# A change to a kernel

A Trainium2 kernel in raw Bass. Each change is traced through the code before it is run; then its result is given, and at the end why.

## The inputs

From the reference program:

~~~python
kernel_name = 'mk_adaln_d1_jaxref_r8_b07b06'
~~~

The reference program's inputs, by name, type and shape:

~~~text
L0_attn_x: float32 [4, 1024, 128]
L0_attn_A_log: float32 [128, 16]
L0_attn_B_param: float32 [128, 16]
L0_attn_C_param: float32 [128, 16]
L0_attn_log_dt: float32 [128]
L0_attn_in_w: float32 [256, 128]
L0_attn_in_b: float32 [256]
L0_attn_out_w: float32 [128, 128]
L0_attn_out_b: float32 [128]
L0_attn_ln_g: float32 [128]
L0_attn_ln_b: float32 [128]
L0_ffn_W_proj: float32 [128, 128]
L0_ffn_b_proj: float32 [128]
L0_ffn_W_gate: float32 [128, 8]
L0_ffn_W1: float32 [8, 128, 512]
L0_ffn_b1: float32 [8, 512]
L0_ffn_ln1_g: float32 [8, 512]
L0_ffn_ln1_b: float32 [8, 512]
L0_ffn_W2: float32 [8, 512, 128]
L0_ffn_b2: float32 [8, 128]
L0_ffn_ln_g: float32 [128]
L0_ffn_ln_b: float32 [128]
L0_c: float32 [4, 128]
L0_wmod: float32 [128, 768]
~~~

## The kernel

This version passes the check below. Parts that the changes do not touch are left out, as marked.

~~~python
import concourse.bass as bass
from concourse import mybir
from contextlib import ExitStack
FP32 = mybir.dt.float32
BF16 = mybir.dt.bfloat16
I32 = mybir.dt.int32
ALU = mybir.AluOpType
ACT = mybir.ActivationFunctionType
AX = mybir.AxisListType
P = 128
B, L, D = 4, 1024, 128
NS = 16
IC = L // P
NT = B * IC
HT = IC // 2
N = B * L
E, H = 8, 512
KC = H // P
CAPACITY = int(2.0 * N / E)
MAX_TILES = N // P + E - 1
QD = 32
JQ = P // QD
LN_EPS = 1e-5
LOG_LO = -18.420680743952367
PJ = D + E
HALVES = (slice(0, NT // 2), slice(NT // 2, NT))
OHC = 8
RANGES = ((0, 24), (24, 8))
LAG = 2
DVE_NORMS = 1
SPARE_BANK_UNITS = (5, 7)
RING = 3
AHEAD = 5
XRING = 3 * RING
TRING = 6
INSIDE = (3, 4, 5, 2, 0, 1, 6, 7)
SLOT = {k: INSIDE[k - TRING] if k >= TRING else k for k in INSIDE}
class Steps:
    def __init__(self, eng, sem):
        self.eng, self.sem, self.base, self.n = eng, sem, 0, 0
    def mark(self, ins):
        ins.then_inc(self.sem, 1)
        self.n += 1
        return self.now()
    def now(self):
        return self.base + self.n
    def settle(self, upto=None):
        self.eng.wait_ge(self.sem, self.now() if upto is None else upto)
    def enter(self, i, per):
        self.start, self.per = self.base + self.n, per
        self.base, self.n = self.start + i * per, 0
    def leave(self, rounds):
        assert self.n == self.per, (self.n, self.per)
        self.base, self.n = self.start + rounds * self.per, 0
def adaln_program(nc, x, A_log, B_param, C_param, log_dt, in_w, in_b, out_w, out_b, ln_g, ln_b,
                  W_proj, b_proj, W_gate, W1, b1, ln1_g, ln1_b, W2, b2, f_ln_g, f_ln_b, c, wmod, out):
    k_pad = nc.dram_tensor("k_pad", [D, 2 * P], FP32, kind="Internal").ap()
    la_rows = nc.dram_tensor("la_rows", [D, NS], FP32, kind="Internal").ap()
    rows = nc.dram_tensor("rows", [N, 3 * D], FP32, kind="Internal").ap()
    out_rows = out.rearrange("b l d -> (b l) d")
    ctx = ExitStack()
    with ctx:
        def sb(name, shape, dt=FP32):
            return ctx.enter_context(nc.sbuf_tensor(name, shape, dt))
        def sem(name):
            return ctx.enter_context(nc.semaphore(name))
        X = sb("X", [P, B, IC, D])
        Hh = sb("Hh", [P, B, IC, D])
        U = sb("U", [P, IC, B, D])
        Z = sb("Z", [P, IC, B, D])
        BIG = sb("BIG", [P, TRING * 4 * JQ * P])
        T = BIG[:, :].rearrange("p (s g j r) -> p s g j r", s=TRING, g=4, j=JQ)
# ... lines 73 to 75 left out
        V = sb("V", [P, QD, P])
        Wst = sb("Wst", [P, (D + 1) * NS])
        XF = U[:, :, :, :].rearrange("p a b d -> p (a b) d")
        KN = BIG[:, 0:NS * P].rearrange("p (n l) -> p n l", n=NS)
        NR = sb("NR", [P, IC, D])
        NTt = sb("NTt", [P, IC, P])
        YT2 = V[:, 0:IC, :]
        YS = sb("YS", [P, 2, 4, P])
        St = sb("St", [P, IC, QD, B])
        Stmp = sb("Stmp", [P, QD, B])
        MOD = sb("MOD", [P, 2, B, D])
        misc = sb("misc", [P, 2 * B + E])
        GT2 = YS[:, 1]
        GL = sb("GL", [P, B, D])
        GLB = sb("GLB", [P, B, D])
        GT = GL[:]
        lngb = sb("lngb", [P, 2, D])
# ... lines 93 to 97 left out
        AL = sb("AL", [P, NS])
        BP = sb("BP", [P, NS])
        CP = sb("CP", [P, NS])
        LD = sb("LD", [P, 1])
        EA = sb("EA", [P, NS])
        DT = sb("DT", [P, 1])
        LA32 = sb("LA32", [P, QD])
        CB32 = sb("CB32", [P, QD])
        LAT = sb("LAT", [P, QD])
        CBT = sb("CBT", [P, QD])
        AQ = sb("AQ", [P, QD])
        KP = sb("KP", [P, 2 * P])
# ... lines 110 to 113 left out
        ident = sb("ident", [P, P])
# ... lines 115 to 118 left out
        ones3 = sb("ones3", [3, P], BF16)
# ... lines 120 to 125 left out
        lnbc = sb("lnbc", [P, 1])
        inwT = sb("inwT", [P, 2 * D])
        inwG = sb("inwG", [P, 2 * D])
        outwT = sb("outwT", [P, D])
        wprT = YS[:, 0, 3, :]
        WPG = sb("WPG", [P, PJ])
        WPB = sb("WPB", [P, B, PJ])
        row_in = sb("row_in", [P, 2 * D])
        in_bias = sb("in_bias", [1, 2 * D])
        row_out = sb("row_out", [3, D])
        row_pj = sb("row_pj", [3, PJ])
        row_pb = sb("row_pb", [3, B * PJ])
        part_out = sb("part_out", [3, D], BF16)
        part_pb = sb("part_pb", [3, B * PJ], BF16)
        below = sb("below", [3, 2])
        gb1 = sb("gb1", [QD, 2, P])
        gb1T = sb("gb1T", [P, 2, E, KC])
        b1n = sb("b1n", [QD, P])
        b1r = sb("b1r", [QD, P])
        b1p = sb("b1p", [QD, 3, P], BF16)
        b2n = sb("b2n", [E, P])
        b2r = sb("b2r", [E, P])
        b2p = sb("b2p", [E, 3, P], BF16)
        BR = BIG[0:3, 2 * E * H:2 * E * H + (E * H + E * D) // 2].bitcast(BF16)
        BR1 = BR[:, 0:E * H].rearrange("p (e h) -> p e h", e=E)
        BR2 = BR[:, E * H:E * (H + D)].rearrange("p (e d) -> p e d", e=E)
        st = sb("st", [P, 2, 2, HT, 6])
        mv = sb("mv", [P, 2, 2, HT, 2])
        ve = sb("ve", [P, 2, 2, HT])
        rs = sb("rs", [P, 2, 2, HT])
        nb = sb("nb", [P, 2, HT])
        tick = sb("tick", [P, 8])
        half = sb("half", [P, IC])
        flat_w = Wst[:, 0:D * NS]
        LG = flat_w[:, 0:NT * E].rearrange("p (t e) -> p t e", e=E)
        top = sb("top", [P, NT])
        flat_r = V[:, IC:IC + 12].rearrange("p g r -> p (g r)")
        RA = flat_r[:, 0:NT * E].rearrange("p (t e) -> p t e", e=E)
        def by_expert(slot, k):
            at = NT * E * (1 + slot) + RANGES[k][0] * E
            return flat_r[:, at:at + RANGES[k][1] * E].rearrange("p (e t) -> p e t", e=E)
# ... lines 167 to 187 left out
        OR = flat_s[:, 0:NT * P // 2].bitcast(BF16).rearrange("p (t r) -> p t r", t=NT)
        OT = flat_s[:, NT * P // 2:NT * P // 2 + NT * 3 * MAX_TILES // 2].bitcast(BF16).rearrange(
# ... lines 190 to 200 left out
        NH = flat_v[:, 0:RING * H].rearrange("p (u h) -> p u h", u=RING)
        AT = flat_v[:, RING * H:2 * RING * H].rearrange("p (u k q) -> p u k q", u=RING, k=KC)
        XG = flat_s[:, 0:XRING * 3 * D].rearrange("p (u d) -> p u d", u=XRING)
        XT = flat_v[:, 2 * RING * H + RING * D:2 * RING * (H + D)].rearrange("p (u d) -> p u d", u=RING)
        FO = flat_w[:, NT * E:NT * E + RING * D].rearrange("p (u d) -> p u d", u=RING)
# ... lines 206 to 209 left out
        PS = ctx.enter_context(nc.psum_tensor("PS", [P, 8, 512], FP32))
        MODP = PS[:, 6:8, :].rearrange("p k (a m d) -> p (k a) m d", a=2, m=2)
# ... lines 212 to 218 left out
        s_w = sem("mixer_weights_loaded")
        s_e = sem("expert_vectors_loaded")
        s_bc = sem("final_norm_rows_loaded")
# ... lines 222 to 248 left out
        s_rp = sem("in_bias_product")
        s_rc = sem("in_bias_copied")
        s_msc = sem("small_products_copied")
        s_inw = sem("in_weights_ready")
        s_r1 = sem("small_products")
        s_wge = sem("router_weight_copied")
        s_r2 = sem("projection_bias_products")
        s_r2c = sem("projection_bias_copied")
        s_r2e = sem("projection_bias_ready")
        s_po = sem("out_bias_ready")
        s_gl = sem("final_gates_ready")
        s_b3 = sem("bias_parts_ready")
        s_br = sem("bias_parts_in_rows")
        s_x0 = sem("first_batch_row_loaded")
        s_vx = sem("input_variances_ready")
        s_rx = sem("input_rstds_ready")
        s_vh = sem("modulated_variances_ready")
        s_rh = sem("modulated_rstds_ready")
        s_nb = sem("norm_shifts_ready")
        s_var1 = sem("hidden_variance_ready")
        s_rsd1 = sem("hidden_rstd_ready")
        s_n = sem("norm_rows_ready")
        s_tp = sem("rows_transposed")
        s_nt = sem("transposes_copied")
# ... lines 273 to 276 left out
        s_sbd = [sem(f"block_states_ready{c2}") for c2 in range(2)]
# ... lines 278 to 304 left out
        s_xt = sem("gathered_transpose_copied")
        s_h = sem("hidden_ready")
        s_nh = sem("hidden_normed")
        s_hp = sem("hidden_transposed")
        s_a = sem("gelu_ready")
        s_o = sem("expert_out")
        s_fo = sem("expert_out_scaled")
        s_f = sem("expert_rows_ready")
        s_sc = [sem(f"rows_scattered{u}") for u in range(RING)]
        s_x1 = sem("x1_ready")
        s_nl = sem("last_x1_rows_normed")
        s_x1b = sem("x1_shifted")
        s_dve = sem("dve_steps")
        s_pool = sem("pool_steps")
        def mod_row(b, m):
            return MODP[:, bass.ds(b, 1), m, :].rearrange("p a d -> p (a d)")
        def pb_product(b):
            return PS[0:3, 0, 0:PJ] if b == B - 1 else PS[0:3, 1, 64 + b * PJ:64 + b * PJ + PJ]
        def proj_banks(q):
            at = 2 if q in SPARE_BANK_UNITS else 6
            return PS[:, at:at + 2, :]
        def bc(ap, shape):
            return ap.to_broadcast(shape)
        def row_onehots(c):
            return nc.vector.tensor_tensor(OR[:, OHC * c:OHC * c + OHC], bc(iota_b[:].unsqueeze(1), [P, OHC, P]),
                                     bc(rowb[:, OHC * c:OHC * c + OHC].unsqueeze(2), [P, OHC, P]), ALU.is_equal)
        block = ctx.enter_context(nc.Block())
        @block.sync
        def _(sp):
            with nc.allow_non_contiguous_dma("small vectors"):
                for dst, src in ((AL[:], A_log), (LD[:], log_dt.rearrange("(d a) -> d a", a=1))):
                    sp.dma_start(dst, src).then_inc(s_ssm, 16)
                sp.dma_start(X[:, 0], x[0].rearrange("(i p) d -> p i d", p=P)).then_inc(s_x0, 16)
                for dst, src in ((BP[:], B_param), (CP[:], C_param)):
                    sp.dma_start(dst, src).then_inc(s_bcp, 16)
                for dst, src in ((outw, out_w), (wpr[:], W_proj), (wgt[:], W_gate),
                                 (bpc[:], b_proj.rearrange("(d a) -> d a", a=1)),
                                 (row_out[:], bass.AP(tensor=out_b.tensor, offset=0, ap=[[0, 3], [1, D]])),
                                 (row_pj[:, 0:D], bass.AP(tensor=b_proj.tensor, offset=0, ap=[[0, 3], [1, D]]))):
                    sp.dma_start(dst, src).then_inc(s_w, 16)
                for b in range(1, B):
                    sp.dma_start(X[:, b], x[b].rearrange("(i p) d -> p i d", p=P)).then_inc(s_x, 16)
            sp.wait_ge(s_la, 1)
            sp.dma_start(la_rows, LA32[:, 0:NS]).then_inc(s_ld, 16)
            sp.wait_ge(s_ld, 16)
            sp.dma_start(Wst[:, 0:D * NS],
                         bass.AP(tensor=la_rows.tensor, offset=0, ap=[[0, P], [1, D * NS]])).then_inc(s_lb, 16)
            sp.wait_ge(s_kp, 1)
            sp.dma_start(k_pad, KP[:]).then_inc(s_kd, 16)
            for dst, src in ((gb1[:, 0, :], ln1_g.rearrange("e (k p) -> (e k) p", p=P)),
                             (gb1[:, 1, :], ln1_b.rearrange("e (k p) -> (e k) p", p=P)),
                             (b1n[:], b1.rearrange("e (k p) -> (e k) p", p=P)), (b2n[:], b2)):
                sp.dma_start(dst, src).then_inc(s_e, 16)
            for m, src in enumerate((f_ln_g, f_ln_b)):
                sp.dma_start(lngb[:, m, :], bass.AP(tensor=src.tensor, offset=0, ap=[[0, P], [1, D]])
                             ).then_inc(s_bc, 16)
            def toeplitz(k):
                for j in range(JQ):
                    src = bass.AP(tensor=k_pad.tensor, offset=(QD * j + 4 * k) * 2 * P,
                                  ap=[[1, P], [2 * P, 4], [1, P]])
                    sp.dma_start(T[:, SLOT[k], :, j, :], src).then_inc(s_t[k], 16)
            sp.wait_ge(s_kd, 16)
            for k in INSIDE[:TRING]:
                toeplitz(k)
# ... lines 369 to 379 left out
            for b in range(B):
                sp.dma_start(rows[b * L:(b + 1) * L, 2 * D:3 * D].rearrange("(i p) d -> p i d", p=P),
                             bc(GL[:, b:b + 1, :], [P, IC, D])).then_inc(s_xf, 16)
            for b in range(B):
                for h in range(2):
# ... lines 385 to 387 left out
                    sp.dma_start(rows[at:at + HT * P, D:2 * D].rearrange("(i p) d -> p i d", p=P),
                                 Hh[:, b, i:i + HT]).then_inc(s_xf, 16)
                    sp.dma_start(out[b, i * P:(i + HT) * P].rearrange("(i p) d -> p i d", p=P),
                                 Hh[:, b, i:i + HT]).then_inc(s_pre, 16)
                sp.wait_ge(s_pje, 2 * b + 2)
                sp.dma_start(rows[b * L:(b + 1) * L, 0:D].rearrange("(i p) d -> p i d", p=P),
                             XF[:, b * IC:(b + 1) * IC, :]).then_inc(s_xf, 16)
            sp.wait_ge(s_pre, 16 * 2 * B)
            for u in range(RING):
                sp.wait_ge(s_sc[u], 16 * (MAX_TILES // RING))
        @block.gpsimd
        def _(pool):
            g = nc.gpsimd
            step = Steps(pool, s_pool)
            def count_up(dst, n, base, per, channel):
                return g.iota(dst, pattern=[[per, n]], base=base, channel_multiplier=channel,
                              allow_small_or_imprecise_dtypes=True)
# ... lines 405 to 419 left out
            g.memset(pick[0:1], 1.0)
            g.memset(ones3[:], 1.0).then_inc(s_one, 1)
            pool.wait_ge(s_iota, 1)
            pool.wait_ge(s_one, 1)
            pool.wait_ge(s_la, 2)
            def v_exponents(c):
                n = QD // 4
                g.tensor_tensor(V[:, c * n:c * n + n, :], bc(iota_d1[:].unsqueeze(1), [P, n, P]),
                                bc(LAT[:, c * n:c * n + n].unsqueeze(2), [P, n, P]), ALU.mult).then_inc(s_vl, 1)
            def rstd(w, h, ready, done, count):
                pool.wait_ge(ready, count)
                step.mark(g.tensor_scalar(ve[:, w, h, :], mv[:, w, h, :, 1], LN_EPS, None, ALU.add))
                step.settle()
                g.tensor_tensor(rs[:, w, h, :], ve[:, w, h, :], half[:, 0:HT], ALU.pow).then_inc(done, 1)
            def zero_states(q):
                n = QD // B
                g.memset(SBk[:, n * q:n * q + n].rearrange("p g j m -> p (g j m)"), 0.0).then_inc(s_sbz, 1)
            def norm_step(q, h):
                if q > 2:
                    pool.wait_ge(s_n, q - 2)
                rstd(1, 1 - h, s_vh, s_rh, q)
                rstd(0, 1 - h, s_vx, s_rx, q + 2)
            def kernel_factors(k):
                half_n = slice(8 * k, 8 * k + 8)
                step.mark(g.tensor_tensor(KN[:, half_n], KN[:, half_n],
                                          bc(CB32[:, half_n].unsqueeze(2), [P, 8, P]), ALU.mult))
            def kernel_sum(n):
                step.settle()
                step.mark(g.tensor_tensor(KN[:, 0:n], KN[:, 0:n], KN[:, n:2 * n], ALU.add))
            rstd(0, 0, s_vx, s_rx, 1)
            pool.wait_ge(s_cb, 1)
            pool.wait_ge(s_ke, 1)
            kernel_factors(0)
            rstd(0, 1, s_vx, s_rx, 2)
# ... lines 454 to 460 left out
            step.settle()
            g.tensor_tensor(KP[:, 0:P], KN[:, 0], KN[:, 1], ALU.add).then_inc(s_kp, 1)
            for q in range(4, 2 * B - 1):
                norm_step(q, q % 2)
                v_exponents(q - 4)
            pool.wait_ge(s_n, 5)
            rstd(1, 0, s_vh, s_rh, 2 * B - 1)
            zero_states(0)
            zero_states(1)
            pool.wait_ge(s_n, 6)
            rstd(1, 1, s_vh, s_rh, 2 * B)
            v_exponents(3)
# ... lines 473 to 477 left out
            count_up(erev[:], E, E, -1, 0)
            count_up(k128[:], IC, 0, P, 0)
            count_up(giota[:], MAX_TILES, 0, 1, 0)
            g.memset(one8[:], 1.0)
            for k in range(2):
                step.mark(g.memset(seg[k][:], 1.0))
            step.settle()
            for k in range(2):
                g.memset(seg[k][:, :, 0:1], 0.0)
            g.affine_select(out=lower[:], in_=onesb[:], pattern=[[1, P]], compare_op=ALU.is_gt, fill=0.0,
                            base=0, channel_multiplier=-1).then_inc(s_one, 1)
            pool.wait_ge(s_gl, 1)
            for q in range(2 * B):
                if q >= 2:
                    pool.wait_ge(s_n, 2 * B + q - 1)
                pool.wait_ge(s_vh, 2 * B + q + 1)
                g.tensor_tensor(rs[:, 1, q % 2, :], ve[:, 1, q % 2, :], half[:, 0:HT], ALU.pow).then_inc(s_rh, 1)
                u, i = q // 2, HT * (q % 2)
                pool.wait_ge(s_x1, q + 1)
                if q == 2 * B - 1:
                    pool.wait_ge(s_nl, DVE_NORMS)
                g.tensor_tensor(Hh[:, u, i:i + HT], X[:, u, i:i + HT], bc(GLB[:, u:u + 1, :], [P, HT, D]),
                                ALU.add).then_inc(s_x1b, 1)
            for n, half_t in enumerate(HALVES):
                pool.wait_ge(s_ot, n + 1)
                g.tensor_tensor(OT[:, half_t, 1, :], OT[:, half_t, 0, :],
                                bc(tiota_b[:, half_t].unsqueeze(2), [P, NT // 2, MAX_TILES]),
                                ALU.mult).then_inc(s_ott, 1)
            pool.wait_ge(s_idx, 1)
            pool.wait_ge(s_xf, 16 * 4 * B)
            last_row = pool.alloc_register("last_row")
            pool.reg_mov(last_row, N - 1)
            last_row = pool.snap(last_row, donate=True, min_val=0, max_val=N - 1)
            def gather(t):
                u = t % XRING
                if t >= XRING:
                    pool.wait_ge(s_f, t - XRING + 1)
                pool.indirect_dma_start(out=XG[:, u, :], out_offset=None, in_=rows,
                                        in_offset=bass.IndirectOffsetOnAxis(ap=idgi[:, t:t + 1], axis=0),
                                        bounds_check=last_row, oob_is_err=False).then_inc(s_g[u], 16)
            def scatter(t):
                if t == 0:
                    pool.wait_ge(s_pre, 16 * 2 * B)
                pool.wait_ge(s_f, t + 1)
                pool.indirect_dma_start(out=out_rows, out_offset=bass.IndirectOffsetOnAxis(ap=idsi[:, t:t + 1], axis=0),
                                        in_=FO[:, t % RING, :], in_offset=None,
                                        bounds_check=last_row, oob_is_err=False).then_inc(s_sc[t % RING], 16)
            for t in range(AHEAD):
                gather(t)
            for t in range(MAX_TILES + RING + 1):
                if t < MAX_TILES + RING:
                    pool.wait_ge(s_var1, t + 1)
                    g.tensor_tensor(rs1[:, t % RING, :], ve1[:, t % RING, :], half[:, 0:2],
                                    ALU.pow).then_inc(s_rsd1, 1)
# ... lines 532 to 536 left out
        def _(act):
# ... lines 538 to 542 left out
            with nc.allow_non_contiguous_dma("small vectors"):
                for dst, src in ((lngc[:], ln_g.rearrange("(d a) -> d a", a=1)),
                                 (lnbc[:], ln_b.rearrange("(d a) -> d a", a=1)),
                                 (in_bias[:], in_b.rearrange("(a e) -> a e", a=1))):
                    act.dma_start(dst, src).then_inc(s_w1, 16)
            act.wait_ge(s_ssm, 32)
            a.activation(EA[:], AL[:], ACT.Exp)
# ... lines 550 to 574 left out
            def tiles(buf, b, h):
                return buf[:, bass.ds(b, 1), HT * h:HT * h + HT, :].rearrange("p a i d -> p (a i) d")
            def normed(src, b, h, before, turned, clear):
                q = 2 * b + h
                act.wait_ge(s_nb, before + q + 1)
                if clear:
                    act.wait_ge(turned, q - 1)
                for i in range(HT):
                    last = a.activation(NR[:, HT * h + i, :], tiles(src, b, h)[:, i, :], ACT.Identity,
                                        bias=nb[:, h, i:i + 1], scale=rs[:, 1, h, i:i + 1])
                last.then_inc(s_n, 1)
            def turned(b, h):
                act.wait_ge(s_tp, 2 * b + h + 1)
                a.copy(NTt[:, HT * h:HT * h + HT, :], PS[:, h, :]).then_inc(s_nt, 1)
            def split_uz(b, h):
                act.wait_ge(s_uz, 2 * b + h + 1)
                src = PS[:, 2 + 2 * h:4 + 2 * h, :].rearrange("p k (a c) -> p (k a) c", a=2)
                a.copy(U[:, HT * h:HT * h + HT, bass.ds(b, 1), :].rearrange("p i a d -> p (i a) d"), src[:, :, 0:D])
                a.activation(Z[:, HT * h:HT * h + HT, bass.ds(b, 1), :].rearrange("p i a d -> p (i a) d"),
                             src[:, :, D:2 * D], ACT.Silu).then_inc(s_uze, 1)
            normed(Hh, 0, 0, 0, s_tp, False)
            act.wait_ge(s_lb, 16)
# ... lines 597 to 618 left out
            def block_states(c2):
                act.wait_ge(s_st, c2 + 1)
                half_g = slice(16 * c2, 16 * c2 + 16)
                for j in (2, 3):
                    a.copy(SBk[QD * j:QD * j + QD, half_g, j, :].rearrange("p g (i b) -> p i g b", b=B),
                           St[QD * j:QD * j + QD, :, half_g]).then_inc(s_sbd[c2], 1)
            block_states(0)
            for k in range(8):
# ... lines 627 to 634 left out
            def gated(q):
                h = q % 2
                act.wait_ge(s_tp2, q + 1)
                if q >= 2:
                    act.wait_ge(s_op, q - 1)
                a.copy(YT2[:, HT * h:HT * h + HT, :], PS[:, h, :]).then_inc(s_nt2, 1)
            def projected(q):
                act.wait_ge(s_pj, q + 1)
                src = proj_banks(q).rearrange("p k (a c) -> p (k a) c", a=2)
                a.copy(XF[:, HT * q:HT * q + HT, :], src[:, :, 0:D])
                a.copy(LG[:, HT * q:HT * q + HT, :], src[:, :, D:PJ]).then_inc(s_pje, 1)
            def turned2(q):
                h = q % 2
                act.wait_ge(s_tp3, q + 1)
                a.copy(NTt[:, HT * h:HT * h + HT, :], PS[:, 4 + h, :]).then_inc(s_nt3, 1)
# ... lines 650 to 667 left out
            def copy_xt(t, u, first):
                act.wait_ge(s_xp, t + 1)
                if not first:
                    act.wait_ge(s_h, t - RING + 1)
                a.copy(XT[:, u, :], PS[:, 4, 0:P]).then_inc(s_xt, 1)
            def gelu(t, u, first):
                e = act.value_load(texpi[0:1, bass.ds(t, 1)], min_val=0, max_val=E - 1)
                act.wait_ge(s_hp, t + 1)
                if not first:
                    act.wait_ge(s_o, t - RING + 1)
                for k in range(KC):
                    a.activation(AT[:, u, k, :], PS[:, 3, P * k:P * k + P], ACT.Gelu,
                                 bias=gb1T[:, 1, bass.ds(e, 1), k],
                                 scale=gb1T[:, 0, bass.ds(e, 1), k]).then_inc(s_a, 1)
            act.wait_ge(s_te, 1)
            for u in range(RING):
# ... lines 684 to 694 left out
        def _(dve):
# ... lines 696 to 725 left out
            def tiles(buf, b, h):
                return buf[:, bass.ds(b, 1), HT * h:HT * h + HT, :].rearrange("p a i d -> p (a i) d")
            def row_stats(src, w, h):
                c = 4 * w + 2 * h
                v.memset(tick[:, c:c + 1], 0.0)
                for i in range(HT):
                    last = v.bn_stats(st[:, w, h, i, :], src[:, i, :])
                return last
            def row_means(w, h):
                c = 4 * w + 2 * h + 1
                v.memset(tick[:, c:c + 1], 0.0)
                for i in range(HT):
                    last = v.bn_aggr(mv[:, w, h, i, :], st[:, w, h, i, :])
                return last
            def shifts(h):
                return v.scalar_tensor_tensor(nb[:, h, :], mv[:, 1, h, :, 0], -1.0, rs[:, 1, h, :],
                                              ALU.mult, ALU.mult)
            def modulate(b, h, first=False, last=False):
                q, o = 2 * b + h, 1 - h
                if not first:
# ... lines 746 to 759 left out
                if not first:
                    dve.wait_ge(s_rh, q)
                    shifts(o).then_inc(s_nb, 1)
                dve.wait_ge(s_rx, q + 1)
                step.settle(scaled)
# ... lines 765 to 769 left out
                step.mark(row_stats(dst, 1, h))
            def three_parts(row, part_row, tmp):
                for m in range(2):
                    step.mark(v.tensor_copy(tmp, row))
                    step.settle()
                    step.mark(v.scalar_tensor_tensor(row, tmp, below[:, m:m + 1], row, ALU.mult, ALU.add))
                    step.settle()
                return v.tensor_copy(part_row, row)
# ... lines 778 to 792 left out
            row_means(1, 1).then_inc(s_vh, 1)
            dve.wait_ge(s_rh, 2 * B)
            shifts(1).then_inc(s_nb, 1)
            dve.wait_ge(s_msc, 1)
            step.mark(v.tensor_copy(cbsT[:, 0, :], misc[:, 0:B]))
# ... lines 798 to 801 left out
            for b in range(B):
                last = v.tensor_scalar(WPB[:, b, :], WPG[:], cbsT[:, 1, b:b + 1], None, ALU.mult)
            last.then_inc(s_wge, 1)
            dve.wait_ge(s_me, 1)
            for m in range(2):
                step.mark(v.scalar_tensor_tensor(GT, MOD[:, m], -1.0, MOD[:, m], ALU.mult, ALU.max))
                step.mark(v.tensor_scalar(GT2, MOD[:, m], 0.0, 2.0, ALU.is_ge, ALU.mult))
                step.settle()
                step.mark(v.tensor_scalar(GT2, GT2, -1.0, None, ALU.add))
                step.mark(v.tensor_scalar(GT, GT, 0.25, None, ALU.max))
                step.settle()
                step.mark(v.tensor_tensor(MOD[:, m], GT, GT2, ALU.mult))
                step.settle()
            dve.wait_ge(s_bc, 32)
            v.tensor_tensor(GL[:], MOD[:, 1], bc(lngb[:, 0:1, :], [P, B, D]), ALU.mult)
            v.tensor_tensor(GLB[:], MOD[:, 1], bc(lngb[:, 1:2, :], [P, B, D]), ALU.mult).then_inc(s_gl, 1)
            dve.wait_ge(s_e, 64)
            for nat, rest, parts in ((b1n, b1r, b1p), (b2n, b2r, b2p)):
                step.mark(v.tensor_copy(parts[:, 0, :], nat[:]))
                step.settle()
                step.mark(v.tensor_tensor(rest[:], nat[:], parts[:, 0, :], ALU.subtract))
                step.settle()
                step.mark(v.tensor_copy(parts[:, 1, :], rest[:]))
# ... lines 825 to 830 left out
            for c2 in range(2):
# ... lines 832 to 837 left out
                for i in range(1, IC - 1):
                    step.mark(v.tensor_tensor(tmp, S[:, i], decay, ALU.mult))
                    step.settle()
                    step.mark(v.tensor_tensor(S[:, i + 1], tmp, sin[:, i], ALU.add))
                    step.settle()
                S = S.rearrange("p i g b -> p g i b")
                v.tensor_tensor(S, S, bc(CBT[:, half_g].unsqueeze(2).unsqueeze(3), [P, 16, IC, B]),
                                ALU.mult).then_inc(s_st, 1)
                dve.wait_ge(s_st, c2 + 1)
                if c2 == 0:
                    dve.wait_ge(s_sbz, B)
                for j in (0, 1):
                    v.tensor_copy(SBk[QD * j:QD * j + QD, half_g, j, :].rearrange("p g (i b) -> p i g b", b=B),
                                  St[QD * j:QD * j + QD, :, half_g]).then_inc(s_sbd[c2], 1)
            three_parts(row_out[:], part_out[:], part_out[:]).then_inc(s_po, 1)
            for k in range(8):
                if k == 3:
                    dve.wait_ge(s_r2c, 1)
                    step.mark(v.tensor_tensor(row_pb[:].rearrange("p (b e) -> p b e", b=B),
                                              row_pb[:].rearrange("p (b e) -> p b e", b=B),
                                              bc(row_pj[:].unsqueeze(1), [3, B, PJ]), ALU.add))
                    step.settle()
                    three_parts(row_pb[:], part_pb[:], part_pb[:]).then_inc(s_r2e, 1)
                dve.wait_ge(s_yt, k + 1)
                zk = Z[:].rearrange("p i b (j g) -> p g j (i b)", g=QD)[:, 4 * k:4 * k + 4]
                src = PS[:, k, :].rearrange("p (g j m) -> p g j m", g=4, j=JQ)
                for g4 in range(4):
                    last = v.tensor_tensor(zk[:, g4], src[:, g4], zk[:, g4], ALU.mult)
                last.then_inc(s_yz, 1)
            def mixer_step(q, shift_earlier=True):
                b, h = q // 2, q % 2
                dve.wait_ge(s_op, q + 1)
                xb, hb = X[:, b, HT * h:HT * h + HT, :], Hh[:, b, HT * h:HT * h + HT, :]
                ps = PS[:, 2 + h, :].rearrange("p (i d) -> p i d", d=D)
                step.mark(v.tensor_tensor(ps, ps, hb, ALU.add))
                step.settle()
                step.mark(v.tensor_scalar(ps, ps, 10.0, -10.0, ALU.min, ALU.max))
                step.settle()
                step.mark(v.tensor_tensor(ps, ps, bc(MOD[:, 0, b:b + 1, :], [P, HT, D]), ALU.mult))
                if q:
                    dve.wait_ge(s_rh, 2 * B + q)
                    shifts(1 - h).then_inc(s_nb, 1)
                step.settle()
                v.tensor_tensor(xb, ps, xb, ALU.add).then_inc(s_x1, 1)
                dve.wait_ge(s_x1, q + 1)
                step.mark(row_stats(xb, 1, h))
                step.settle()
                step.mark(row_means(1, h))
                step.settle()
                v.tensor_scalar(ve[:, 1, h, :], mv[:, 1, h, :, 1], LN_EPS, None, ALU.add).then_inc(s_vh, 1)
            def normed_here(q):
                h = q % 2
                dve.wait_ge(s_rh, 2 * B + q + 1)
                dve.wait_ge(s_tp3, q - 1)
                for i in range(HT):
                    last = v.tensor_scalar(NR[:, HT * h + i, :], X[:, q // 2, HT * h + i, :],
                                           mv[:, 1, h, i, 0:1], rs[:, 1, h, i:i + 1], ALU.subtract, ALU.mult)
                last.then_inc(s_nl, 1)
            for q in range(2 * B):
                mixer_step(q)
            normed_here(2 * B - 1)
            def assign(k):
# ... lines 900 to 910 left out
                v.tensor_tensor(Mb[:, rng], bc(erev[:].unsqueeze(1), wide), bc(top[:, rng].unsqueeze(2), wide),
                                ALU.is_equal).then_inc(s_m, 1)
            def flat(ap):
                return ap.rearrange("p e t -> p (e t)")
            def running_counts(k):
                a, n = RANGES[k]
                dve.wait_ge(s_cnt, k + 1)
                totals = PS[:, 2 * k + 1, 0:n * E].rearrange("p (t e) -> p e t", e=E)
                step.mark(v.tensor_copy(tot[k], totals))
                step.settle()
                if k:
                    step.mark(v.tensor_tensor(tot[1][:, :, 0:1], tot[1][:, :, 0:1],
                                              inc[0][:, :, RANGES[0][1] - 1:RANGES[0][1]], ALU.add))
                    step.settle()
                step.mark(v.tensor_tensor_scan(flat(inc[k]), flat(seg[k][:]), flat(tot[k]), 0.0, ALU.mult, ALU.add))
                step.settle()
# ... lines 927 to 976 left out
            for half_t in HALVES:
                v.tensor_tensor(OT[:, half_t, 0, :], bc(giota_b[:].unsqueeze(1), wide),
                                bc(tilb[:, half_t].unsqueeze(2), wide), ALU.is_equal).then_inc(s_ot, 1)
            dve.wait_ge(s_row, 2)
            for c4 in range(2, NT // OHC):
# ... lines 982 to 1004 left out
            v.tensor_copy(idsi[:], ids).then_inc(s_idx, 1)
            def expert_step(t, k, rounds=None):
                static = isinstance(t, int)
                u, w = k % RING, (k - 1) % RING
# ... lines 1009 to 1038 left out
                if final:
                    dve.wait_ge(s_rsd1, t)
                    dve.wait_ge(s_fo, t - RING)
                    v.scalar_tensor_tensor(FO[:, w, :], FO[:, w, :], rs1[:, w, 1:2], token[:, D:2 * D],
                                           ALU.mult, ALU.add).then_inc(s_f, 1)
                if stats:
                    step.settle()
                    v.tensor_scalar(ve1[:, u, pairs], mv1[:, u, pairs, 1], LN_EPS, None, ALU.add).then_inc(s_var1, 1)
            step.mark(v.memset(ve1[:], 1.0))
            step.settle()
            def rounds_at(t):
                done = (t - RING - 1) // RING
                return done if done > 0 else None
# ... lines 1052 to 1061 left out
        def _(pe):
            m = nc.tensor
            def fill(bank, rows, n):
                for _ in range(n):
                    m.matmul(PS[:, bank, :], ident[:], rows, start=True, stop=True)
# ... lines 1067 to 1071 left out
            for b in range(B):
                m.matmul(MODP[:, b].rearrange("p m d -> p (m d)"), bc(scT[:, b:b + 1], [P, P]), wmf[:, 0:2 * D],
                         start=True, stop=False, skip_group_check=True)
                m.matmul(MODP[:, b, 1, :], ones3[0:1, :], ones3[0:1, :], start=False, stop=True,
                         skip_group_check=True).then_inc(s_mod, 1)
            pe.wait_ge(s_w0, 16)
            m.transpose(PS[:, 0, 0:D], inw[:, 0, :], ident[:])
            m.transpose(PS[:, 0, D:2 * D], inw[:, 1, :], ident[:]).then_inc(s_iwt, 1)
            for k, col in enumerate((2, 5)):
                for b in range(B):
                    last = m.matmul(PS[:, 2 + k, b * D:b * D + D], bc(scT[:, b:b + 1], [P, P]), wm[:, col, :],
                                    start=True, stop=True)
            last.then_inc(s_gp, 1)
            pe.wait_ge(s_w, 96)
            m.transpose(PS[:, 5, 0:D], outw, ident[:])
            m.transpose(PS[:, 5, D:2 * D], wpr[:], ident[:]).then_inc(s_ptr, 1)
            pe.wait_ge(s_iwc, 1)
            pe.wait_ge(s_w1, 48)
            m.matmul(PS[0:3, 4, 0:2 * D], bc(lnbc[:], [P, 3]), inwT[:], start=True, stop=False, skip_group_check=True)
            m.matmul(PS[0:3, 4, 0:2 * D], one_row[:], in_bias[:], start=False, stop=True,
                     skip_group_check=True).then_inc(s_rp, 1)
            pe.wait_ge(s_etr, 1)
            m.matmul(PS[:, 5, 256:260], wm[:, 3, :], scT[:], start=True, stop=True)
# ... lines 1095 to 1097 left out
            def rows_turn(h, q):
                pe.wait_ge(s_n, q + 1)
                for i in range(HT):
                    last = m.transpose(PS[:, h, P * i:P * i + P], NR[:, HT * h + i, :], ident[:])
                last.then_inc(s_tp, 1)
            def in_products(h, q, clear):
                if clear:
                    pe.wait_ge(s_uze, q - 1)
                for k in range(2):
                    m.matmul(PS[:, 2 + 2 * h + k, :].rearrange("p (a c) -> p a c", a=2), pick[:],
                             bc(row_in[:].unsqueeze(1), [P, 2, 2 * D]), start=True, stop=False, skip_group_check=True)
                pe.wait_ge(s_nt, q + 1)
                for i in range(HT):
                    dst = PS[:, 2 + 2 * h + i // 2, i % 2 * 256:i % 2 * 256 + 256]
                    last = m.matmul(dst, NTt[:, HT * h + i, :], inwG[:], start=False, stop=True, skip_group_check=True)
                last.then_inc(s_uz, 1)
# ... lines 1114 to 1132 left out
            m.transpose(PS[:, 2, 0:QD], gb1[:, 0, :], ident[0:QD, 0:QD])
            m.transpose(PS[:, 2, QD:2 * QD], gb1[:, 1, :], ident[0:QD, 0:QD]).then_inc(s_ptr, 1)
            def inside(k):
                pe.wait_ge(s_t[k], 16 * JQ)
                for g in range(4 * k, 4 * k + 4):
                    for j in range(JQ):
                        last = m.matmul(PS[QD * j:QD * j + QD, k, g % 4 * P:g % 4 * P + P], Um[:, :, QD * j + g],
                                 T[:, SLOT[k], g % 4, j, :], start=(g % 4 == 0), stop=False, skip_group_check=True)
                last.then_inc(s_in, 1)
# ... lines 1142 to 1153 left out
            def between(k):
                if k % 4 == 0:
                    pe.wait_ge(s_sbd[k // 4], JQ)
                for g in range(4 * k, 4 * k + 4):
                    last = m.matmul(PS[:, k, g % 4 * P:g % 4 * P + P], SBk[:, g].rearrange("p j m -> p (j m)"),
                                    V[:, g, :], start=False, stop=True, skip_group_check=True)
                last.then_inc(s_y, 1)
            def back(k):
                pe.wait_ge(s_ys, k + 1)
                for g in range(4):
                    last = m.transpose(PS[:, k, P * g:P * g + P], YS[:, k % 2, g, :], ident[:])
                last.then_inc(s_yt, 1)
# ... lines 1166 to 1178 left out
            back(7)
            def gated_turn(q):
                for i in range(HT):
                    last = m.transpose(PS[:, q % 2, P * i:P * i + P], Z[:, HT * (q % 2) + i, q // 2, :], ident[:])
                last.then_inc(s_tp2, 1)
            def gated_out(q):
                h = q % 2
                if q >= 2:
                    pe.wait_ge(s_x1, q - 1)
                if q <= LAG:
                    fill(6, MOD[:, 0].rearrange("p b d -> p (b d)"), 1)
                m.matmul(PS[:, 2 + h, :].rearrange("p (i d) -> p i d", i=HT), ones3[:],
                         bc(part_out[:].unsqueeze(1), [3, HT, D]), start=True, stop=False, skip_group_check=True)
                pe.wait_ge(s_nt2, q + 1)
                for i in range(HT):
                    last = m.matmul(PS[:, 2 + h, P * i:P * i + P], YT2[:, HT * h + i, :], outwT[:],
                                    start=False, stop=True, skip_group_check=True)
                last.then_inc(s_op, 1)
            def rows_turn2(q):
                if q < 2 * B - DVE_NORMS:
                    pe.wait_ge(s_n, 2 * B + q + 1)
                else:
                    pe.wait_ge(s_nl, q - (2 * B - DVE_NORMS) + 1)
                for i in range(HT):
                    last = m.transpose(PS[:, 4 + q % 2, P * i:P * i + P], NR[:, HT * (q % 2) + i, :], ident[:])
                last.then_inc(s_tp3, 1)
            def project(q):
# ... lines 1206 to 1221 left out
            def counts(k):
                a, n = RANGES[k]
                if k == 0:
                    pe.wait_ge(s_one, 2)
                pe.wait_ge(s_m, k + 1)
                mb = Mb[:, a:a + n].rearrange("p t e -> p (t e)")
                m.matmul(PS[:, 2 * k, 0:n * E], lower[:], mb, start=True, stop=True)
                m.matmul(PS[:, 2 * k + 1, 0:n * E], onesb[:], mb, start=True, stop=True).then_inc(s_cnt, 1)
            pe.wait_ge(s_yz, 1)
            fill(0, SBk[:, 0:QD // B].rearrange("p g j m -> p (g j m)")[:, 0:512], 2)
            pe.wait_ge(s_yz, 8)
            gated_turn(0)
            pe.wait_ge(s_po, 1)
            pe.wait_ge(s_r2e, 1)
            for q in range(2 * B + LAG + 1):
                n = q - LAG
                if q + 1 < 2 * B:
                    gated_turn(q + 1)
                if q < 2 * B:
                    gated_out(q)
                early = 2 * B - DVE_NORMS <= n < 2 * B
                if early:
                    rows_turn2(n)
                if n >= 1:
                    project(n - 1)
                if 0 <= n < 2 * B and not early:
                    rows_turn2(n)
                if n == 2 * B - 1:
                    counts(0)
            spare = MOD[:, 0].rearrange("p b d -> p (b d)")
            fill(4, spare, 2)
            counts(1)
            fill(4, spare, 8)
# ... lines 1255 to 1264 left out
            def rows_in(t, k, rounds):
                pe.wait_ge(s_g[k], 16 * rounds)
                m.transpose(PS[:, 4, 0:P], XG[:, k, 0:D], ident[:]).then_inc(s_xp, 1)
            def experts(i, name):
                regs = [pe.alloc_register(f"experts_{name}{q}") for q in range(4 * RING)]
                pe.load(regs, texpr[0:1, bass.ds(i, 1), 0:4 * RING].rearrange("p a c -> p (a c)"))
                return [pe.snap(r, donate=True, min_val=0, max_val=E - 1) for r in regs]
            def up(t, u, e):
                pe.wait_ge(s_xt, t + 1)
                m.matmul(PS[:, u, :], XT[:, u, :], W1s[:, bass.ds(e, 1), :].rearrange("p a h -> p (a h)"),
                         start=True, stop=False)
                m.matmul(PS[:, u, :], ones3[:], BR1[:, bass.ds(e, 1), :].rearrange("p a h -> p (a h)"),
                         start=False, stop=True).then_inc(s_h, 1)
            def turn(t, u):
                pe.wait_ge(s_nh, t + 1)
                for k in range(KC):
                    last = m.transpose(PS[:, 3, P * k:P * k + P], NH[:, u, P * k:P * k + P], ident[:])
                last.then_inc(s_hp, 1)
            def down(t, u, e, first):
                dst = PS[:, 5 + u, 0:D]
                if not first:
                    pe.wait_ge(s_fo, t - RING + 1)
                for k in range(KC):
                    pe.wait_ge(s_a, KC * t + k + 1)
                    m.matmul(dst, AT[:, u, k, :], W2s[:, bass.ds(e, 1), k, :].rearrange("p a d -> p (a d)"),
                             start=(k == 0), stop=False)
                m.matmul(dst, ones3[:], BR2[:, bass.ds(e, 1), :].rearrange("p a d -> p (a d)"),
                         start=False, stop=True).then_inc(s_o, 1)
            def tile_step(t, k, c, e):
                static = isinstance(t, int)
                u, after = k % RING, (k + RING) % XRING
                if not static or t + 2 < MAX_TILES:
                    up(t + 2, (u + 2) % RING, e[k + RING])
                if not static or t + RING < MAX_TILES:
                    rows_in(t + RING, after, c + 1 + (k + RING) // XRING)
                if not static or t >= 1:
                    down(t - 1, (u - 1) % RING, e[k], static and t - 1 < RING)
                turn(t, u)
# ... lines 1303 to 1323 left out
_INS = ['L0_attn_x', 'L0_attn_A_log', 'L0_attn_B_param', 'L0_attn_C_param', 'L0_attn_log_dt', 'L0_attn_in_w',
# ... lines 1325 to 1327 left out
_OUTS = [((4, 1024, 128), 'float32')]
def kernel(**inputs):
# ... lines 1330 to 1335 left out
    for name in _INS:
        a = _np.ascontiguousarray(inputs[name])
        arrays[f"in_{name}_dram"] = a
        args.append(nc.dram_tensor(f"in_{name}_dram", a.shape, _mybir.dt.from_np(a.dtype), kind="ExternalInput").ap())
    for i, (shape, dtype) in enumerate(_OUTS):
        dt = _mybir.dt.from_np(_np.dtype(dtype))
        args.append(nc.dram_tensor(f"out_{i}_dram", shape, dt, kind="ExternalOutput").ap())
# ... lines 1343 to 1347 left out
~~~

## The check

Each version is built for the chip and then run in the instruction-level simulator with its race detector on. The run must end, and the outputs must be finite and agree with the reference within bounds. A version can fail by a data race, a semaphore race, a deadlock, NaN or inf, wrong values, a read of memory that it has not written, or a refusal by the build. The simulator fills memory that was never written with NaN and refuses most reads of bytes that still belong to an earlier tile. The race detector takes semaphore waits and drains, with what follows from them, as order. Queue order serves between TensorE's matmuls and transposes, except in the row-tile case below; on another engine it does not order a compute instruction's write after an earlier compute instruction's read, whatever the distance. It also counts as data races, when nothing orders them, two engines on one PSUM bank and 32-partition quadrant, reads included; two matmuls from different row tiles of one tiling mode into one bank and quadrant; and two Pool instructions in which different Q7 cores both read or both write the same 16 partitions, the cores being counted from each operand's start partition. A wait on an engine's compute instruction covers its earlier compute instructions. Most reads of SBUF or PSUM bytes last written under another tensor's name are refused, padding included.

## Change 1, to the kernel above

~~~diff
--- before.py
+++ after.py
@@ -132,10 +132,9 @@
         WPB = sb("WPB", [P, B, PJ])
         row_in = sb("row_in", [P, 2 * D])
         in_bias = sb("in_bias", [1, 2 * D])
-        row_out = sb("row_out", [3, D])
+        outb = sb("outb", [P, D])
         row_pj = sb("row_pj", [3, PJ])
         row_pb = sb("row_pb", [3, B * PJ])
-        part_out = sb("part_out", [3, D], BF16)
         part_pb = sb("part_pb", [3, B * PJ], BF16)
         below = sb("below", [3, 2])
         gb1 = sb("gb1", [QD, 2, P])
@@ -154,6 +153,7 @@
         ve = sb("ve", [P, 2, 2, HT])
         rs = sb("rs", [P, 2, 2, HT])
         nb = sb("nb", [P, 2, HT])
+        neg = sb("neg", [P, 2, HT])
         tick = sb("tick", [P, 8])
         half = sb("half", [P, IC])
         flat_w = Wst[:, 0:D * NS]
@@ -311,6 +311,7 @@
         s_fo = sem("expert_out_scaled")
         s_f = sem("expert_rows_ready")
         s_sc = [sem(f"rows_scattered{u}") for u in range(RING)]
+        s_hb = sem("biased_rows_ready")
         s_x1 = sem("x1_ready")
         s_nl = sem("last_x1_rows_normed")
         s_x1b = sem("x1_shifted")
@@ -339,7 +340,6 @@
                     sp.dma_start(dst, src).then_inc(s_bcp, 16)
                 for dst, src in ((outw, out_w), (wpr[:], W_proj), (wgt[:], W_gate),
                                  (bpc[:], b_proj.rearrange("(d a) -> d a", a=1)),
-                                 (row_out[:], bass.AP(tensor=out_b.tensor, offset=0, ap=[[0, 3], [1, D]])),
                                  (row_pj[:, 0:D], bass.AP(tensor=b_proj.tensor, offset=0, ap=[[0, 3], [1, D]]))):
                     sp.dma_start(dst, src).then_inc(s_w, 16)
                 for b in range(1, B):
@@ -355,8 +355,8 @@
                              (gb1[:, 1, :], ln1_b.rearrange("e (k p) -> (e k) p", p=P)),
                              (b1n[:], b1.rearrange("e (k p) -> (e k) p", p=P)), (b2n[:], b2)):
                 sp.dma_start(dst, src).then_inc(s_e, 16)
-            for m, src in enumerate((f_ln_g, f_ln_b)):
-                sp.dma_start(lngb[:, m, :], bass.AP(tensor=src.tensor, offset=0, ap=[[0, P], [1, D]])
+            for row, src in ((lngb[:, 0, :], f_ln_g), (lngb[:, 1, :], f_ln_b), (outb[:], out_b)):
+                sp.dma_start(row, bass.AP(tensor=src.tensor, offset=0, ap=[[0, P], [1, D]])
                              ).then_inc(s_bc, 16)
             def toeplitz(k):
                 for j in range(JQ):
@@ -486,12 +486,20 @@
                 g.memset(seg[k][:, :, 0:1], 0.0)
             g.affine_select(out=lower[:], in_=onesb[:], pattern=[[1, P]], compare_op=ALU.is_gt, fill=0.0,
                             base=0, channel_multiplier=-1).then_inc(s_one, 1)
+            pool.wait_ge(s_n, 2 * B)
+            pool.wait_ge(s_bc, 48)
+            pool.wait_ge(s_sbd[1], JQ)
+            for b in range(B):
+                g.tensor_tensor(Hh[:, b], Hh[:, b], bc(outb[:].unsqueeze(1), [P, IC, D]), ALU.add).then_inc(s_hb, 1)
             pool.wait_ge(s_gl, 1)
             for q in range(2 * B):
                 if q >= 2:
                     pool.wait_ge(s_n, 2 * B + q - 1)
                 pool.wait_ge(s_vh, 2 * B + q + 1)
                 g.tensor_tensor(rs[:, 1, q % 2, :], ve[:, 1, q % 2, :], half[:, 0:HT], ALU.pow).then_inc(s_rh, 1)
+                if q < 2 * B - DVE_NORMS:
+                    pool.wait_ge(s_rh, 2 * B + q + 1)
+                    g.tensor_tensor(nb[:, q % 2, :], neg[:, q % 2, :], rs[:, 1, q % 2, :], ALU.mult).then_inc(s_nb, 1)
                 u, i = q // 2, HT * (q % 2)
                 pool.wait_ge(s_x1, q + 1)
                 if q == 2 * B - 1:
@@ -812,7 +820,7 @@
                 step.settle()
                 step.mark(v.tensor_tensor(MOD[:, m], GT, GT2, ALU.mult))
                 step.settle()
-            dve.wait_ge(s_bc, 32)
+            dve.wait_ge(s_bc, 48)
             v.tensor_tensor(GL[:], MOD[:, 1], bc(lngb[:, 0:1, :], [P, B, D]), ALU.mult)
             v.tensor_tensor(GLB[:], MOD[:, 1], bc(lngb[:, 1:2, :], [P, B, D]), ALU.mult).then_inc(s_gl, 1)
             dve.wait_ge(s_e, 64)
@@ -849,7 +857,6 @@
                 for j in (0, 1):
                     v.tensor_copy(SBk[QD * j:QD * j + QD, half_g, j, :].rearrange("p g (i b) -> p i g b", b=B),
                                   St[QD * j:QD * j + QD, :, half_g]).then_inc(s_sbd[c2], 1)
-            three_parts(row_out[:], part_out[:], part_out[:]).then_inc(s_po, 1)
             for k in range(8):
                 if k == 3:
                     dve.wait_ge(s_r2c, 1)
@@ -867,16 +874,11 @@
             def mixer_step(q, shift_earlier=True):
                 b, h = q // 2, q % 2
                 dve.wait_ge(s_op, q + 1)
-                xb, hb = X[:, b, HT * h:HT * h + HT, :], Hh[:, b, HT * h:HT * h + HT, :]
+                xb = X[:, b, HT * h:HT * h + HT, :]
                 ps = PS[:, 2 + h, :].rearrange("p (i d) -> p i d", d=D)
-                step.mark(v.tensor_tensor(ps, ps, hb, ALU.add))
-                step.settle()
                 step.mark(v.tensor_scalar(ps, ps, 10.0, -10.0, ALU.min, ALU.max))
                 step.settle()
                 step.mark(v.tensor_tensor(ps, ps, bc(MOD[:, 0, b:b + 1, :], [P, HT, D]), ALU.mult))
-                if q:
-                    dve.wait_ge(s_rh, 2 * B + q)
-                    shifts(1 - h).then_inc(s_nb, 1)
                 step.settle()
                 v.tensor_tensor(xb, ps, xb, ALU.add).then_inc(s_x1, 1)
                 dve.wait_ge(s_x1, q + 1)
@@ -884,6 +886,10 @@
                 step.settle()
                 step.mark(row_means(1, h))
                 step.settle()
+                if q >= 2:
+                    dve.wait_ge(s_rh, 2 * B + q - 1)
+                    dve.wait_ge(s_nb, 2 * B + q - 1)
+                v.tensor_scalar(neg[:, h, :], mv[:, 1, h, :, 0], -1.0, None, ALU.mult)
                 v.tensor_scalar(ve[:, 1, h, :], mv[:, 1, h, :, 1], LN_EPS, None, ALU.add).then_inc(s_vh, 1)
             def normed_here(q):
                 h = q % 2
@@ -1082,7 +1088,7 @@
                     last = m.matmul(PS[:, 2 + k, b * D:b * D + D], bc(scT[:, b:b + 1], [P, P]), wm[:, col, :],
                                     start=True, stop=True)
             last.then_inc(s_gp, 1)
-            pe.wait_ge(s_w, 96)
+            pe.wait_ge(s_w, 80)
             m.transpose(PS[:, 5, 0:D], outw, ident[:])
             m.transpose(PS[:, 5, D:2 * D], wpr[:], ident[:]).then_inc(s_ptr, 1)
             pe.wait_ge(s_iwc, 1)
@@ -1185,10 +1191,9 @@
                 h = q % 2
                 if q >= 2:
                     pe.wait_ge(s_x1, q - 1)
-                if q <= LAG:
-                    fill(6, MOD[:, 0].rearrange("p b d -> p (b d)"), 1)
-                m.matmul(PS[:, 2 + h, :].rearrange("p (i d) -> p i d", i=HT), ones3[:],
-                         bc(part_out[:].unsqueeze(1), [3, HT, D]), start=True, stop=False, skip_group_check=True)
+                pe.wait_ge(s_hb, q // 2 + 1)
+                m.matmul(PS[:, 2 + h, :], ident[:], Hh[:, q // 2, HT * h:HT * h + HT].rearrange("p i d -> p (i d)"),
+                         start=True, stop=False, skip_group_check=True)
                 pe.wait_ge(s_nt2, q + 1)
                 for i in range(HT):
                     last = m.matmul(PS[:, 2 + h, P * i:P * i + P], YT2[:, HT * h + i, :], outwT[:],
@@ -1239,6 +1244,8 @@
                     gated_turn(q + 1)
                 if q < 2 * B:
                     gated_out(q)
+                if n == 0:
+                    fill(6, MOD[:, 0].rearrange("p b d -> p (b d)"), 3)
                 early = 2 * B - DVE_NORMS <= n < 2 * B
                 if early:
                     rows_turn2(n)
~~~

### Trace

1. The hunks in order:
- Allocations: `row_out` [3, D] and `part_out` [3, D] BF16 go; `outb` [P, D] and `neg` [P, 2, HT] come.
- Semaphores: `s_hb` is added; the declaration `s_po = sem("out_bias_ready")` is untouched.
- SP: the `row_out` load leaves the `s_w` list (six DMAs become five); a third DMA, into `outb`, joins `s_bc`.
- Pool: after `lower`, waits on `s_n`, `s_bc`, `s_sbd[1]`, then four adds `Hh[:, b] += outb`, each raising `s_hb`. In the q loop, `nb = neg * rs` raises `s_nb`.
- DVE: `s_bc` wait 32 becomes 48; the `three_parts(row_out...)` line goes; `mixer_step` loses the `hb` add and the `shifts`, and gains `neg`.
- PE: `s_w` wait 96 becomes 80; `gated_out` swaps the bias matmul for `ident` times `Hh`, with an `s_hb` wait; the bank 6 filler moves to `n == 0`.

2. Space. `outb` is 512 B per partition in place of 512 B for `row_out` and 256 B for `part_out`; `neg` adds 2 * 4 * 4 = 32 B. Growth is nil or negative even with padding of this order, so no sum is needed.

3. `s_w` and `s_bc` counts. The `s_w` tuple now holds outw, wpr, wgt, bpc and row_pj: 5 * 16 = 80, equal to the new PE wait. `s_bc` gets 3 * 16 = 48, equal to both the DVE and the Pool wait. Both ask for the full count, which the Trainium skill's page on DMA requires for data to have landed. Other waits on these semaphores, if any, are in lines left out.

4. `outb` bytes. The DMA writes all 128 partitions by a [[0, P], [1, D]] source; Pool reads them after `pool.wait_ge(s_bc, 48)`. The first read is ordered after the write, under the same name.

5. Pool writes to `Hh`. Do ACT's `normed(Hh, ...)` reads come first? `s_n` reaches 8 = 2 * B only after the eighth normalisation, and `pool.wait_ge(s_n, 2 * B)` asks for 8. DVE's writes and statistics of `Hh` precede the `s_nb` increments on which ACT waited. The in-place add is elementwise on one set of partitions, so each Q7 core handles its own 16. Closed.

6. The new matmul. Stationary `ident` is [128, 128], moving `Hh[:, b, 4h:4h+4]` is [128, 512] FP32, output one 2 KiB bank, 2 or 3. `start=True` clears the bank, then four 128-column products add with `start=False`. For q = 0 the wait is `s_hb` >= 1, for q = 3 it is >= 2, for q = 7 it is >= 4; four adds give 4. The value equals product + bias + Hh, as before, then the clamp. Operand shape and accumulation hold.

7. Later overwrite of `Hh` by Pool for `s_x1b`. It waits `s_x1` >= q + 1; DVE raises that after `s_op` >= q + 1, which the matmul that read this half precedes. The read is done before the overwrite.

8. `neg` and `nb`. DVE writes `neg[:, h]` just before `ve`, whose `s_vh` increment covers the earlier write on the same engine. Pool waits `s_vh` >= 9 + q, computes `rs`, waits `s_rh` >= 9 + q, then writes `nb`. At q = 2, DVE waits `s_rh` >= 9 and `s_nb` >= 9, so Pool has read `ve` and `neg` of q = 0. Pool's rewrite of `nb` at q = 2 waits `s_n` >= 9, after ACT read the first one. At q = 7 no `nb` is written, since DVE normalises that unit: seven increments, from 8 to 15, as the old `shifts` for q = 1..7 gave.

9. Filler. Three matmuls into bank 6 run at n = 0, that is q = 2, ahead of `project(0)` at n = 1. TensorE order is in program order per the Trainium skill's TensorE page, so the later group in that bank simply starts afresh. The body of `project` is left out.

10. The removed `three_parts(row_out[:], part_out[:], part_out[:]).then_inc(s_po, 1)`. Which wait goes with it? PE holds, after the last `back(7)` and before the loop: `gated_turn(0)`, then `pe.wait_ge(s_po, 1)`, then `pe.wait_ge(s_r2e, 1)`. Is that wait removed? The `gated_out` hunk is `-1185,10 +1191,9`, leaving an offset of 5; the next is `-1239,6 +1244,8`, also offset 5. Nothing between them changes, and the next hunk's first context line is `gated_turn(q + 1)`, already inside the loop. So the wait stays.

11. Who raises `s_po` now? The only printed increment is the removed line. A second increment in a line left out would have made the one-count wait satisfiable before `part_out` was ready in the passing version; its name "out_bias_ready" fits the single producer. With the increment gone, `s_po` stays at 0.

12. Following it. PE stops at `s_po` >= 1. No `gated_out(0)` is issued, so `s_op` stays at 0; DVE stands at `dve.wait_ge(s_op, 1)` in `mixer_step(0)`. Hence `s_vh` never reaches 9 and Pool stands in its q = 0 trip, ahead of its increments of `s_x1b`. ACT gets no further projected rows. SP cannot finish its closing waits. No engine has another path to raise `s_po`.

13. Weighing. The new accesses of steps 4 to 9 are ordered by their own waits, and the engines that reach them before the stop do so soundly. The stranded wait on `s_po` holds on every schedule, so the forecast is that the run does not end, with PE stuck before the output-projection loop.

Verdict before the run: it deadlocks (chance of passing: 2 in 100).

### Result

The version deadlocked.

~~~text
DeadlockException: Deadlock detected!
simulate(): machine quiescent with 24 timeline(s) still parked — deadlock:
  core 0 I-129: parked on SemWait { wait: SyncWait { sync_type: semaphore, id: 223, ant_name: Some("x1_shifted"), wait_mode: sem_ge_imm, wait_value: Some(1), wait_reg: None }, receive_overhead_ns: 0 }
  core 0 I-2035: parked on SemWait { wait: SyncWait { sync_type: semaphore, id: 181, ant_name: Some("out_products"), wait_mode: sem_ge_imm, wait_value: Some(1), wait_reg: None }, receive_overhead_ns: 7 }
  core 0 I-299: parked on SemWait { wait: SyncWait { sync_type: semaphore, id: 160, ant_name: Some("modulated_variances_ready"), wait_mode: sem_ge_imm, wait_value: Some(9), wait_reg: None }, receive_overhead_ns: 35 }
[cut]
~~~

## Trying a fix

Steps 10 to 12 found this fault. The printed lines fit them: `x1_shifted` 1, `out_products` 1 and `modulated_variances_ready` 9 are the waits behind the stopped TensorE; its own line on `out_bias_ready` is likely in the cut part. The repair drops the wait whose producer and product `part_out` both went.

~~~diff
--- before.py
+++ after.py
@@ -1237,5 +1237,4 @@
             pe.wait_ge(s_yz, 8)
             gated_turn(0)
-            pe.wait_ge(s_po, 1)
             pe.wait_ge(s_r2e, 1)
             for q in range(2 * B + LAG + 1):
~~~

Nothing reads `part_out` now, and `s_r2e` comes later on the same DVE queue than the removed increment, so it keeps the order that `s_po` gave. `s_hb` orders the new operand. The mixer loop runs for the first time: `s_nb` reaches 15, and the reuse of `neg`, `nb` and `rs` is covered by `s_rh`, `s_nb` and `s_n`. What remains is a left-out line, or the changed order of the sum moving a value past the bounds. Chance of passing: 88 in 100.

The patched version passed the check.

The run confirms that the stranded wait was the only thing that failed the check; it was not run on a chip. The patch cures the fault: nothing reads `part_out` any more, and the new operand keeps its own wait on `s_hb`. It gives up no part of the change. The declaration of `s_po` is left without a printed user and could go too. The try took TensorE's own line in the message as likely; it was not shown.

## Why change 1 failed

The deciding rule comes from the code: a wait for a count of 1 needs an increment that still runs. Before the change, DVE's `three_parts` line supplied it, and the wait guarded TensorE's read of `part_out`. The Trainium skill's page on hangs names unsatisfiable semaphore waits as a usual cause, so a chip would hang there too (not run).

The trace in hindsight. Step 10 and the conclusion of step 11 decided it and hold: the diff's offsets showed the wait still standing, and its only printed increment gone. One argument in step 11 is too strong: a second increment would have let the wait pass too early only if it could come before `part_out` was written, and one ordered after that write would have done no harm. Step 11 rested partly on left-out lines, since another `s_po` increment could stand there; the deadlock, and the pass once the wait was gone, bear it out. Steps 5 and 9 also leaned on left-out parts, of DVE's `modulate` and of `project`. The patched version keeps the lines of steps 4 to 9, so their orderings stand in the simulator.

To carry over. When a change removes a producer together with its semaphore increment, search every engine's program for waits on that semaphore, including unchanged lines between hunks, and check that each can still be met.
